# Two transformer layers: causal and masked-window attention, gated feed-forward, layer normalisation

A Trainium2 kernel in raw Bass, and a series of changes to it. Each change is traced through the code, then its result is given.

The kernel runs two layers over 2048 tokens, each as a projection, an attention block and a feed-forward block. Attention works through eight groups of four heads: `pe` computes scores, `dve` takes row maxima, `pe` recomputes shifted scores transposed, `act` exponentiates them into a two-slot `prob`, `pool` zeroes the masked cells with `affine_select`, and `pe` multiplies by staged values from the three-slot `vst`. Work on `prob` goes by quads, one block of key rows by one half of the query columns for four heads. Counting semaphores such as `exp_done`, `masked`, `values_done` and `v_staged` order the engines, and `pool` waits on its own counts wherever its eight cores could meet on the same partitions. The first and last group are written out, and on `pe` and `act` the six between run in a register loop of two trips.

## The inputs

The reference program's inputs, by name, type and shape:

~~~text
L0_attn_x: float32 [2, 1024, 256]
L0_attn_w_qkv: float32 [256, 768]
L0_attn_w_out: float32 [256, 256]
L0_attn_b_out: float32 [256]
L0_ffn_W_up: float32 [1024, 256]
L0_ffn_W_gate: float32 [1024, 256]
L0_ffn_W_down: float32 [256, 1024]
L1_attn_Wq: float32 [256, 256]
L1_attn_Wkv: float32 [256, 128]
L1_attn_Wo: float32 [256, 256]
L1_attn_bo: float32 [256]
L1_ffn_w_gate: float32 [1024, 256]
L1_ffn_w_up: float32 [1024, 256]
L1_ffn_w_down: float32 [256, 1024]
~~~

## The kernel

This version passes the check below. Parts that the changes do not touch are left out, as marked.

~~~python
from contextlib import ExitStack
import numpy as np
import concourse.bass as bass
from concourse import mybir
ALU = mybir.AluOpType
ACT = mybir.ActivationFunctionType
AX = mybir.AxisListType
F32 = mybir.dt.float32
F32R = mybir.dt.float32r
BF16 = mybir.dt.bfloat16
P = 128
B, T, D = 2, 1024, 256
TOK = B * T
NT = TOK // P
TB = T // P
KD = D // P
H, HD = 16, 16
HG = 4
NG = H // HG
N = B * NG
E = 1024
KE = E // P
CH = 512
NC = TOK // CH
RING = 4
CT = CH // P
WIN, GLOB = 32, 64
PARTS = 3
Q_PART = (0, 0, 0, 1, 1, 2)
K_PART = (0, 1, 2, 0, 1, 0)
NPAIR = len(Q_PART)
BUFS = 3
NPOS = 9
LN_EPS = 1e-5
QUANT_EPS = 1e-8
# ... lines 36 to 40 left out
    def __init__(self, index):
        self.index = index
        self.first_row = 0 if index == 0 else NPOS
        self.score_rows = self.first_row + NPAIR * HD
        self.rows = self.score_rows + 2
        self.key_sets = HG if index == 0 else 3
        self.kv_width = D if index == 0 else D // HG
def maximum_columns(layer, qt):
    return (0, (qt + 1) * P) if layer.index == 0 else (GLOB, T)
def cut(lo, hi):
    return [(a, min(b, hi)) for a, b in ((max(lo, c), c + CH) for c in range(0, T, CH)) if a < min(b, hi)]
def score_steps(qt):
    i0 = qt * P
    turn = max(GLOB, i0 + WIN)
    steps = [("left", a, b, 0) for a, b in cut(GLOB, turn)]
    steps += [("right", a, b, 0) for a, b in cut(turn, T)]
    steps += [("turn", a, b, 0) for a, b in cut(turn, i0 + 3 * WIN)]
    steps += [("band", a, b, a - (i0 - WIN)) for a, b in cut(max(GLOB, i0 - WIN), min(T, i0 + P + WIN))]
    return sorted(steps, key=lambda s: s[1] // CH)
def key_tile(layer, kt):
    if layer.index == 0:
        return kt * P, P
    j0 = GLOB + kt * P
    return j0, min(P, T - j0)
def columns_of(layer, half, kt):
    lo, hi = half * CH, (half + 1) * CH
    return (max(lo, kt * P), hi) if layer.index == 0 else (max(lo, GLOB), hi)
def quads_of(layer):
    return [(half, kt) for half in range(2) for kt in range(TB)
            if columns_of(layer, half, kt)[0] < columns_of(layer, half, kt)[1]]
def mask_pieces(layer, half, kt):
    lo, hi = columns_of(layer, half, kt)
    j0, rows = key_tile(layer, kt)
    if layer.index == 0:
        pieces = [(0, P, j0, j0 + P, 1, 0)]
    else:
        pieces = [(r, r + GLOB, j0 + r + GLOB * s - WIN, j0 + r + GLOB * s + WIN, 2 * s - 1, WIN + 1)
                  for r in range(0, rows, GLOB) for s in range(2)]
    pieces = [(r0, r1, max(a, lo), min(b, hi), side, far) for r0, r1, a, b, side, far in pieces]
    return [piece for piece in pieces if piece[2] < piece[3]]
# ... lines 81 to 129 left out
def project(nc, sem, sb, K, L, dram, prep):
# ... lines 131 to 157 left out
    NW = 3 * D if i == 0 else D + 2 * L.kv_width
    with ExitStack() as st:
# ... lines 160 to 179 left out
        def is_q(m):
            return m < KD
        def rows_of(m):
            return P if i == 0 or is_q(m) else L.kv_width
        def sent_before(u, k):
            return len(range(k, u, RING))
# ... lines 186 to 223 left out
        if i == 0:
            @block.gpsimd
            def _(pool):
                nc.gpsimd.memset(K.ones[:], 1.0).then_inc(ones_set, 1)
                nc.gpsimd.memset(K.power[:], -0.5).then_inc(ones_set, 1)
                pool.wait_ge(x_loaded[NC - 1], 16)
                for j, wt in enumerate(dram.ffn[0]):
                    wt = wt.rearrange("(k p) n -> p k n", p=P)
                    pool.dma_start(wf[:, j, :].rearrange("p (k n) -> p k n", k=wt.shape[1]), wt
                                   ).then_inc(ffn_loaded, 16)
                pool.dma_start(K.identb[:], dram.identb).then_inc(const_loaded, 16)
                pool.dma_start(K.tri[:], dram.tri).then_inc(const_loaded, 16)
                pool.dma_start(K.band[:], dram.band).then_inc(const_loaded, 16)
                for j in range(2):
                    pool.dma_start(K.bias[:, j, :], dram.bias[j].to_broadcast((P, D))).then_inc(const_loaded, 16)
                pool.wait_ge(const_loaded, 16 * 5)
        @block.scalar
        def _(act):
# ... lines 242 to 253 left out
            def second_part(u):
                r = rows_of(units[u][1])
                act.wait_ge(rest1, u + 1)
                nc.scalar.copy(part[u % RING][0:r, 1, :], rest[0:r, u % RING, :]).then_inc(part2, 1)
# ... lines 258 to 295 left out
            def scaled(c):
                if c >= 1:
                    dve.wait_ge(xt_full, turns.index((c - 1, 1, 1)) + 1)
                for t in range(CT):
                    nc.vector.tensor_scalar(xc[:, t, :], x[:, CT * c + t, :], cw[:, 3, CT * c + t:CT * c + t + 1],
                                            None, ALU.mult).then_inc(xc_ready, 1)
# ... lines 302 to 308 left out
            def third_part(u):
                r = rows_of(units[u][1])
                dve.wait_ge(part2, u + 1)
                nc.vector.tensor_tensor(part[u % RING][0:r, 2, :], rest[0:r, u % RING, :], part[u % RING][0:r, 1, :],
                                        ALU.subtract).then_inc(part3, 1)
# ... lines 314 to 350 left out
        def _(pe):
            if i == 0:
                pe.wait_ge(ident_loaded, 16)
            for n, (c, s, k) in enumerate(turns):
# ... lines 355 to 360 left out
                for j in range(CT):
                    src = xc[:, j, k * P:(k + 1) * P] if s else x[:, CT * c + j, k * P:(k + 1) * P]
                    last = nc.tensor.transpose(ps[:, n % 2, j * P:(j + 1) * P], src, ident[:])
                last.then_inc(xt_full, 1)
            pe.wait_ge(xt_act, len(turns) // 2)
            pe.wait_ge(xt_dve, len(turns) // 2)
            pe.wait_ge(w_loaded, 16 * (1 + i))
            for what, u in order:
                if what == "v":
# ... lines 370 to 383 left out
                    else:
                        pe.wait_ge(vt_done, 3 * (u + 1))
                        for t in range(TB):
                            j0 = GLOB + t * P
                            last = nc.tensor.transpose(ps[:, 6 + u, t * HG * HD:(t + 1) * HG * HD],
                                                       vt[L.kv_width:P, u, j0:j0 + P],
                                                       ident[L.kv_width:P, L.kv_width:P])
                    last.then_inc(v_full, 1)
                    continue
                b, m, c = units[u]
# ... lines 394 to 400 left out
                for k in range(KD):
                    last = nc.tensor.matmul(ps[:, 2 + u % 4, :], w[:, k, m * P:(m + 1) * P],
                                            src[:, k, t0:t0 + CH], start=(k == 0), stop=(k == KD - 1))
                last.then_inc(proj_full, 1)
class Operands:
    def __init__(self, nc, sem, K, L, dram):
        tag = str(L.index)
        self.K, self.L, self.dram = K, L, dram
        self.loaded = [sem(f"operands_loaded{tag}{k}") for k in range(BUFS)]
        self.const_rows = [sem(f"constant_rows{tag}{k}") for k in range(2)]
        self.sent = [sem(f"parts_sent{tag}{k}") for k in range(RING)]
        self.loads = 2 * NPAIR + L.index
        self.consts = 1 + L.index
    def constants(self, sp, buf):
        L, kop, kpos = self.L, self.K.kop, self.dram.kpos
        sp.dma_start(kop[L.score_rows:L.rows, buf, :, :],
                     kpos[NPOS - 2:NPOS, 0:1, :].to_broadcast((2, L.key_sets, T))).then_inc(self.const_rows[buf // (BUFS - 1)], 16)
        if L.index == 1:
            sp.dma_start(kop[0:NPOS, buf, :, :], kpos).then_inc(self.const_rows[buf // (BUFS - 1)], 16)
    def load(self, sp, n):
        L, qop, kop, buf = self.L, self.K.qop, self.K.kop, n % BUFS
# ... lines 422 to 431 left out
def attend(nc, sem, sb, K, L, dram, prep):
# ... lines 433 to 437 left out
    NU, NX, NQ = HG * TB, HG * len(quads), len(quads)
    last_quad = [max(q for q in range(NQ) if quads[q][0] == half) for half in range(2)]
    operands, qop, kop = K.operands, K.qop, K.kop
    loaded = operands.loaded
    S_BANK, T_BANK, O_BANK, SIDE = 0, 4, 6, 7
    turn_loaded = sem("turning_operand_loaded") if i == 1 else None
    fills = sem("constants_filled" + tag)
    FILLS = 2 + 2 * i
    v_staged = sem("v_staged" + tag)
    residual = prep.residual
    s_full = sem("s_full" + tag)
    max_done = sem("max_done" + tag)
# ... lines 450 to 454 left out
    w_loaded = sem("ffn_loaded1") if i == 1 else None
    pieces = [mask_pieces(L, *quad) for quad in quads]
    upto = [sum(len(p) for p in pieces[:q + 1]) for q in range(len(quads))]
    w_cut = sem("ffn_weights_cut") if i == 1 else None
    t_full = sem("t_full" + tag)
    exp_done = sem("exp_done" + tag)
    masked = sem("masked" + tag)
    values_done = sem("values_done" + tag)
    evicted = sem("evicted" + tag)
    o_turned = sem("o_turned" + tag)
    o_rec = sem("o_rec" + tag)
    normed = prep.normed
    with ExitStack() as st:
        turn = sb(st, "qturn", [P, HG, T], BF16) if i == 1 else None
        v_heads = HG if i == 0 else 1
        vst = sb(st, "vst" + tag, [P, BUFS, TB + i, v_heads, 2 * HD], F32)
        prob = sb(st, "prob" + tag, [P, 2, HG, CH], F32)
        wf = K.staging
        negm = sb(st, "negm" + tag, [P, NU], F32)
        mpart = sb(st, "mpart" + tag, [P, 2, P // 2], BF16)
        mrow = sb(st, "mrow" + tag, [P, P], BF16)
        ot = sb(st, "ot" + tag, [P, CH], F32)
        rec = sb(st, "rec" + tag, [P, 2, CT * HG], F32)
        first = plan(L, False, True, False, False)
        start = plan(L, False, True, True, False)
        steady = plan(L, True, True, True, False)
        final = with_preparation(plan(L, True, False, True, True), NQ)
        def all_groups(eng, step):
            step(0, 0, start)
            with eng.Fori(0, (N - 2) // BUFS) as turn_:
                for r in range(BUFS):
                    step(turn_ * BUFS + (r + 1), (r + 1) % BUFS, steady)
            step(N - 1, (N - 1) % BUFS, final)
        block = st.enter_context(nc.Block())
        @block.sync
        def _(sp):
            def load_turn(n):
                sp.dma_start(turn[0:NPOS, :, :], dram.qturn[n]).then_inc(turn_loaded, 16)
            def send_rows(n):
                sp.wait_ge(m_copied, n + 1)
                if i == 1 and n + 1 < N:
                    load_turn(n + 1)
                for k in range(2):
                    sp.dma_start(qop[RS + k:RS + k + 1, n % BUFS, :, :].rearrange("o h t -> o (h t)"),
                                 mrow[k * P // 2:k * P // 2 + NU, :]).then_inc(m_sent, 16)
            if i == 1:
# ... lines 501 to 503 left out
            for k in range(RING):
                sp.wait_ge(operands.sent[k], K.parts_in_dram[k])
            operands.constants(sp, BUFS - 1)
            operands.load(sp, BUFS - 1)
            sp.dma_start(prep.wo[:], dram.wo[i].rearrange("(k p) n -> p k n", p=P)).then_inc(prep.wo_loaded, 16)
            send_rows(0)
# ... lines 510 to 514 left out
            for n in range(N - 1):
                if 1 <= n <= N - BUFS:
                    sp.wait_ge(values_done, n * NQ)
                    operands.load(sp, n - 1 + BUFS)
                send_rows(n + 1)
        @block.gpsimd
        def _(pool):
            if i == 1:
                nc.gpsimd.memset(turn[:], 0.0).then_inc(fills, 1)
                pool.wait_ge(fills, 1)
            nc.gpsimd.memset(mpart[:], 0.0).then_inc(fills, 1)
            nc.gpsimd.memset(vst[:], 1.0).then_inc(fills, 1)
            if i == 1:
                pool.wait_ge(fills, 3)
                nc.gpsimd.memset(vst[GLOB:P, :, TB, :, :], 0.0).then_inc(fills, 1)
            pool.wait_ge(fills, FILLS)
            def stage(n, buf):
                if i == 0:
                    nc.gpsimd.tensor_copy(vst[:, buf, :, :, 0:HD],
                                          K.v_all[:, one(n), :, :].rearrange("p o t (h d) -> p (o t) h d", h=HG)
                                          ).then_inc(v_staged, 1)
                else:
                    nc.gpsimd.tensor_copy(vst[:, buf, 0:TB, 0, 0:HD],
                                          K.v_all[:, one(n), :, :].rearrange("p o t d -> p (o t) d")
                                          ).then_inc(v_staged, 1)
                    nc.gpsimd.tensor_copy(vst[0:GLOB, buf, TB:TB + 1, 0, 0:HD], K.v_all[0:GLOB, one(n), TB - 1, :]
                                          ).then_inc(v_staged, 1)
            def step(group, buf, steps):
                for what, k, later in steps:
                    n = group + later
                    if what == "exp":
                        quad = k // HG
                    if what == "exp" and k % HG == HG - 1 and pieces[k // HG]:
                        j0 = key_tile(L, quads[k // HG][1])[0]
                        pool.wait_ge(exp_done, n * NX + (k + 1))
                        for m, (r0, r1, a, b, side, far) in enumerate(pieces[k // HG]):
                            before = n * upto[-1] + upto[k // HG] - len(pieces[k // HG]) + m
                            if i == 1 and before > 0:
                                pool.wait_ge(masked, before)
                            cells = prob[r0:r1, k // HG % 2, :, a % CH:a % CH + b - a]
                            nc.gpsimd.affine_select(out=cells, in_=cells, pattern=[[0, HG], [side, b - a]],
                                                    compare_op=ALU.is_ge, fill=zero, base=side * (a - j0 - r0) - far,
                                                    channel_multiplier=-side).then_inc(masked, 1)
                    elif what == "stage":
                        if steps is not start:
                            pool.wait_ge(values_done, group * NQ)
                        if i == 1:
                            pool.wait_ge(masked, group * upto[-1] + upto[1])
                        stage(n, (buf + 1) % BUFS)
                        pool.wait_ge(v_staged, (n + 1) * (1 + i))
                    elif what == "inverse":
                        if i == 1:
                            pool.wait_ge(masked, group * upto[-1] + upto[quad])
                        prep.inverse(pool, k, 0)
                        pool.wait_ge(prep.rstd[0], k + 1)
            zero = nc.gpsimd.to_reg(0.0)
            stage(0, 0)
            for t in range(NT):
                nc.gpsimd.tensor_tensor(K.x[:, t, :], K.x[:, t, :], K.bias[:, i, :], ALU.add).then_inc(residual, 1)
            pool.wait_ge(residual, NT)
            pool.wait_ge(v_staged, 1 + i)
            step(0, 0, start)
            for n in range(1, N - 1):
                step(n, n % BUFS, steady)
            step(N - 1, (N - 1) % BUFS, final)
        def score_banks(u):
            return ps[:, S_BANK + 2 * (u % 2):S_BANK + 2 * (u % 2) + 2, :].rearrange("p a c -> p (a c)")
        @block.vector
        def _(dve):
            def step(group, buf, steps):
                for what, k, later in steps:
                    n = group + later
                    if what == "max":
                        lo, hi = maximum_columns(L, k % TB)
                        dve.wait_ge(s_full, n * NU + (k + 1))
                        nc.vector.tensor_reduce(negm[:, k:k + 1], score_banks(k)[:, lo:hi], AX.X, ALU.max,
                                                negate=True).then_inc(max_done, 1)
                    elif what == "rows":
                        dve.wait_ge(max_done, n * NU + NU)
                        if steps is first:
                            dve.wait_ge(fills, FILLS)
                        nc.vector.tensor_copy(mpart[:, 0, 0:NU], negm[:]).then_inc(m_high, 1)
                        dve.wait_ge(m_high, n + 1)
                        nc.vector.tensor_tensor(mpart[:, 1, 0:NU], negm[:], mpart[:, 0, 0:NU],
                                                ALU.subtract).then_inc(m_cut, 1)
                        dve.wait_ge(m_turned, n + 1)
                        if steps is not first:
                            dve.wait_ge(m_sent, n * 32)
                        nc.vector.tensor_copy(mrow[:], ps[:, SIDE, :].bitcast(BF16)[:, 0:P]).then_inc(m_copied, 1)
                    elif what == "norm":
                        dve.wait_ge(o_turned, n * 2 + (k + 1))
                        if k == 1:
                            dve.wait_ge(normed, n * 2 + 1)
                        side = ps[:, SIDE, :].rearrange("p (a d) -> p a d", d=2 * HD)
                        nc.vector.reciprocal(rec[:, k, :], side[:, :, HD]).then_inc(o_rec, 1)
                        dve.wait_ge(o_rec, n * 2 + (k + 1))
                        nc.vector.tensor_tensor(
                            attn[:, one(n), k * CT:(k + 1) * CT, :].rearrange("p o t (h d) -> p (o t) h d", h=HG),
                            side[:, :, 0:HD].rearrange("p (t h) d -> p t h d", h=HG),
                            rec[:, k, :].rearrange("p (t h) -> p t h", h=HG).unsqueeze(3)
                            .to_broadcast((P, CT, HG, HD)), ALU.mult,
                        ).then_inc(normed, 1)
                    elif what == "cut":
                        j, cols = k // 2, slice(k % 2 * E, (k % 2 + 1) * E)
                        dve.wait_ge(w_loaded, 16 * (j + 1))
                        nc.vector.tensor_copy(K.wffn[:, j, 0, cols], wf[:, cols]).then_inc(w_cut, 1)
                        dve.wait_ge(w_cut, 2 * k + 1)
                        nc.vector.tensor_tensor(K.wffn[:, j, 1, cols], wf[:, cols],
                                                K.wffn[:, j, 0, cols].bitcast(F32), ALU.subtract).then_inc(w_cut, 1)
                    elif what in Preparation.STEPS:
                        prep.dve(dve, what, k)
# ... lines 626 to 628 left out
        def _(act):
            def step(group, buf, steps):
                for what, k, later in steps:
                    n = group + later
                    if what == "exp":
                        half, kt = quads[k // HG]
                        lo, hi = columns_of(L, half, kt)
                        rows = key_tile(L, kt)[1]
                        q = k // HG
                        if k % HG == 0 and (q >= 2 or steps is not start):
                            act.wait_ge(values_done, n * NQ + (q - 1))
                        act.wait_ge(t_full, n * NX + (k + 1))
                        nc.scalar.activation(prob[0:rows, q % 2, k % HG, lo % CH:lo % CH + hi - lo],
                                             ps[0:rows, T_BANK + k % 2, lo % CH:lo % CH + hi - lo],
                                             ACT.Exp).then_inc(exp_done, 1)
                    elif what == "evict":
                        act.wait_ge(values_done, n * NQ + (last_quad[k] + 1))
                        if k == 1:
                            act.wait_ge(o_turned, n * 2 + 1)
                        nc.scalar.copy(ot[:], ps[:, O_BANK, :]).then_inc(evicted, 1)
                    elif what in Preparation.STEPS:
                        prep.act(act, what, k)
            all_groups(act, step)
        @block.tensor
        def _(pe):
            def score(u, par):
                h, qt = u // TB, u % TB
                i0 = qt * P
                S = score_banks(u)
                q = qop[0:RS, par, h, i0:i0 + P]
                def mm(a, b, lhs, rhs, start):
                    return nc.tensor.matmul(S[:, a:b], lhs, rhs, start=start, stop=True, skip_group_check=True)
                if i == 0:
                    for a, b in cut(0, i0 + P):
                        mm(a, b, q, kop[0:RS, par, h, a:b], True)
                    return mm(i0, i0 + P, identb[:], tri[:], False)
                begun = set()
                for what, a, b, off in score_steps(qt):
                    start = a // CH not in begun
                    begun.add(a // CH)
                    if what == "band":
                        last = mm(a, b, identb[:], band[:, off:off + b - a], start)
                    elif what == "turn":
                        last = mm(a, b, turn[0:RS, h, i0:i0 + P], kop[0:RS, par, 0, a:b], start)
                    else:
                        last = mm(a, b, q, kop[0:RS, par, 0 if what == "left" else 1, a:b], start)
                return last
            def shifted(k, par):
                half, kt = quads[k // HG]
                h = k % HG
                lo, hi = columns_of(L, half, kt)
                j0, rows = key_tile(L, kt)
                q = qop[0:RA, par, h, :]
                def mm(a, b, lhs, rhs, start):
                    return nc.tensor.matmul(ps[0:rows, T_BANK + k % 2, a % CH:a % CH + b - a], lhs, rhs, start=start,
                                            stop=True, skip_group_check=True)
                if i == 0:
                    return mm(lo, hi, kop[0:RA, par, h, j0:j0 + P], q[:, lo:hi], True)
                start = True
                for v, a, b in ((1, 0, j0 + WIN), (2, j0 + WIN, j0 + 3 * WIN), (0, j0 + 3 * WIN, T)):
                    a, b = max(a, lo), min(b, hi)
                    if a < b:
                        last = mm(a, b, kop[0:RA, par, v, j0:j0 + rows], q[:, a:b], start)
                        start = False
                return last
            def values(qd, par):
                half, kt = quads[qd]
                lo, hi = columns_of(L, half, kt)
                vt_ = kt if key_tile(L, kt)[1] == P else TB
                opening = qd == 0 or quads[qd - 1][0] != half
                uniform = opening and i == 1 and half == 0
                if uniform:
                    for t in range(TB):
                        for h in range(HG):
                            nc.tensor.matmul(ps[32 * h:32 * h + 32, O_BANK, 0:GLOB], vst[:, par, t, 0, :],
                                             K.ones[:, 0:GLOB], start=(t == 0), stop=True, skip_group_check=True)
                for h in range(HG):
                    last = nc.tensor.matmul(ps[32 * h:32 * h + 32, O_BANK, lo % CH:lo % CH + hi - lo],
                                            vst[:, par, vt_, h % v_heads, :],
                                            prob[:, qd % 2, h, lo % CH:lo % CH + hi - lo],
                                            start=opening and not uniform, stop=True, skip_group_check=True)
                return last
            def step(group, buf, steps):
                for what, k, later in steps:
                    n = group + later
                    b = (buf + later) % BUFS
                    if what == "max":
                        if k == 0:
                            if steps is first:
                                pe.wait_ge(operands.const_rows[0], 16 * operands.consts * (BUFS - 1))
                            elif steps is steady:
                                pe.wait_ge(operands.const_rows[1], 16 * operands.consts)
                            pe.wait_ge(loaded[b], times_used(n, b) * (16 * operands.loads))
                            if i == 1:
                                pe.wait_ge(turn_loaded, n * 16 + 16)
                        if steps is not first or k >= 2:
                            pe.wait_ge(max_done, n * NU + (k - 1))
                        score(k, b).then_inc(s_full, 1)
                    elif what == "rows":
                        pe.wait_ge(m_cut, n + 1)
                        if steps is not first:
                            pe.wait_ge(normed, n * 2 - 1)
                        nc.tensor.transpose(ps[:, SIDE, :].bitcast(BF16)[:, 0:P],
                                            mpart[:].rearrange("p k u -> p (k u)"), identb[:]).then_inc(m_turned, 1)
                    elif what == "exp":
                        if k == 0:
                            pe.wait_ge(m_sent, n * 32 + 32)
                            pe.wait_ge(v_staged, (n + 1) * (1 + i))
                        if k >= 2 or steps is not start:
                            pe.wait_ge(exp_done, n * NX + (k - 1))
                        shifted(k, b).then_inc(t_full, 1)
                    elif what == "values":
                        half = quads[k][0]
                        if k > 0 and half != quads[k - 1][0]:
                            pe.wait_ge(evicted, n * 2 + 1)
                        elif k == 0 and steps is not start:
                            pe.wait_ge(evicted, n * 2)
                        pe.wait_ge(exp_done, n * NX + HG * (k + 1))
                        if pieces[k]:
                            pe.wait_ge(masked, n * upto[-1] + upto[k])
                        values(k, b).then_inc(values_done, 1)
                    elif what == "norm":
                        pe.wait_ge(evicted, n * 2 + (k + 1))
                        if k == 1 and not (steps is final and later == 0):
                            pe.wait_ge(m_copied, n + 2)
                        elif k == 1 or steps is not start:
                            pe.wait_ge(normed, n * 2 + k)
                        else:
                            pe.wait_ge(m_copied, 1)
                        for j in range(CT):
                            last = nc.tensor.transpose(ps[:, SIDE, j * P:(j + 1) * P], ot[:, j * P:(j + 1) * P],
                                                       ident[:])
                        last.then_inc(o_turned, 1)
                    elif what in Preparation.STEPS:
                        prep.pe(pe, what, k)
            used = [0] * BUFS
            def times_used(n, b):
                return used[b]
            for b in range(BUFS):
                used[b] = 1
            step(-1, -1, first)
            step(0, 0, start)
            with pe.Fori(0, (N - 2) // BUFS) as turn_:
                for r in range(BUFS):
                    used[(r + 2) % BUFS] = turn_ + (1 + (r + 2) // BUFS)
                    step(turn_ * BUFS + (r + 1), (r + 1) % BUFS, steady)
            step(N - 1, (N - 1) % BUFS, final)
class Preparation:
    STEPS = ("gather", "turn_attn", "copy_attn", "project", "add", "inverse", "normalise", "turn_x", "high", "low")
# ... lines 778 to 804 left out
    def bank(self, c, k):
        return self.K.ps[:, (0, 2, 6, 6)[c] + k, :]
    def dve(self, dve, what, c):
# ... lines 808 to 823 left out
        elif what == "add":
            dve.wait_ge(self.residual, NT)
            for half in range(2):
                t0 = CT * c + 2 * half
# ... lines 828 to 838 left out
    def mean_and_variance(self, dve, c, second):
        nc, x = self.nc, self.K.x
        for t in range(CT * c, CT * c + CT):
            dve.wait_ge(self.added[second], t // 2 + 1)
            nc.vector.bn_stats(self.stats[:, second, t, :], x[:, t, :]).then_inc(self.stat[second], 1)
        for t in range(CT * c, CT * c + CT):
            dve.wait_ge(self.stat[second], t + 1)
            nc.vector.bn_aggr(self.mv[:, second, t, :], self.stats[:, second, t, :]).then_inc(self.mean_done[second], 1)
    def normalise(self, dve, c, second):
        nc, x = self.nc, self.K.x
        dve.wait_ge(self.rstd[second], c + 1)
        for t in range(CT * c, CT * c + CT):
            nc.vector.tensor_scalar(x[:, t, :], x[:, t, :], self.mv[:, second, t, 0:1],
                                    self.inv[:, second, 1, t:t + 1], ALU.subtract, ALU.mult
                                    ).then_inc(self.normal[second], 1)
    def inverse(self, pool, c, second):
        nc = self.nc
        tiles = slice(CT * c, CT * c + CT)
        pool.wait_ge(self.mean_done[second], CT * (c + 1))
        nc.gpsimd.tensor_scalar(self.inv[:, second, 0, tiles], self.mv[:, second, tiles, 1], LN_EPS, 0.0, ALU.add,
                                ALU.add).then_inc(self.eps_done[second], 1)
        pool.wait_ge(self.eps_done[second], c + 1)
        nc.gpsimd.tensor_tensor(self.inv[:, second, 1, tiles], self.inv[:, second, 0, tiles], self.K.power[:],
                                ALU.pow).then_inc(self.rstd[second], 1)
    def act(self, act, what, c):
        nc = self.nc
        if what == "high":
            if c >= 2:
                act.wait_ge(self.gate_full, KE * (c - 1))
            for k in range(KD):
                act.wait_ge(self.n_full, c * KD + k + 1)
                nc.scalar.copy(self.xs[:, c % 2, 0, k, :], self.bank(c, k)).then_inc(self.n_hi, 1)
    def pe(self, pe, what, c):
        nc, K = self.nc, self.K
        if what == "turn_attn":
# ... lines 874 to 876 left out
            for k in range(KD):
                for j in range(CT):
                    last = nc.tensor.transpose(self.bank(c, k)[:, j * P:(j + 1) * P], self.ag[:, j, k * P:(k + 1) * P],
                                               K.ident[:])
                last.then_inc(self.a_full, 1)
        elif what == "project":
            if c == 0:
                pe.wait_ge(self.wo_loaded, 16)
            pe.wait_ge(self.a_done, KD * (c + 1))
            for half in range(2):
                for j in range(2 * half, 2 * half + 2):
                    for k in range(KD):
                        last = nc.tensor.matmul(self.bank(c, half)[:, (j % 2) * D:(j % 2 + 1) * D],
                                                self.at[:, k, j * P:(j + 1) * P], self.wo[:, k, :],
                                                start=(k == 0), stop=(k == KD - 1))
                last.then_inc(self.y_full, 1)
        elif what == "turn_x":
            pe.wait_ge(self.normal[0], CT * (c + 1))
            for k in range(KD):
                for j in range(CT):
                    last = nc.tensor.transpose(self.bank(c, k)[:, j * P:(j + 1) * P],
                                               K.x[:, CT * c + j, k * P:(k + 1) * P], K.ident[:])
                last.then_inc(self.n_full, 1)
def feed_forward(nc, sem, sb, K, L, dram, prep):
    i = L.index
# ... lines 902 to 917 left out
    with ExitStack() as st:
# ... lines 919 to 929 left out
            def _(sp):
                for c in range(NC):
                    sp.wait_ge(prep.normal[1], CT * (c + 1))
                    sp.dma_start(out_dst[:, CT * c:CT * c + CT, :], x[:, CT * c:CT * c + CT, :]).then_inc(stored, 16)
                sp.wait_ge(stored, 16 * NC)
        @block.gpsimd
        def _(pool):
            for u in range(NC * KE):
                c, e = u // KE, u % KE
                pool.wait_ge(h_hi, u + 1)
                nc.gpsimd.tensor_tensor(hs[:, e, 1, :], hf[:, u % 2, :], hs[:, e, 0, :].bitcast(F32),
                                        ALU.subtract).then_inc(h_lo, 1)
                for what, k in between.get(u, ()):
                    if what == "inverse":
                        prep.inverse(pool, k, 0)
                if e == 3 and c >= 1:
                    prep.inverse(pool, c - 1, 1)
            prep.inverse(pool, NC - 1, 1)
        @block.scalar
        def _(act):
            def round_hidden(u):
                c, e = u // KE, u % KE
                act.wait_ge(hid, u + 1)
                if c >= 1 and e == 0:
                    act.wait_ge(down_full, 2 * c)
                nc.scalar.copy(hs[:, e, 0, :], hf[:, u % 2, :]).then_inc(h_hi, 1)
# ... lines 956 to 968 left out
            def add_second(c):
                for half in range(2):
                    t0 = CT * c + 2 * half
                    dst = x[:, t0:t0 + 2, :].rearrange("p t d -> p (t d)")
                    dve.wait_ge(down_full, 2 * c + half + 1)
                    nc.vector.scalar_tensor_tensor(out=dst, in0=ps[:, 4 + half, :],
                                                   scalar=K.scales[:, 2:3] if i == 0 else 1.0, in1=dst,
                                                   op0=ALU.mult, op1=ALU.add).then_inc(prep.added[1], 1)
                prep.mean_and_variance(dve, c, 1)
# ... lines 978 to 995 left out
        def _(pe):
            def unit(u):
# ... lines 998 to 1000 left out
                for which, weights, full in ((0, wup, up_full), (1, wgate, gate_full)):
# ... lines 1002 to 1004 left out
                    for k in range(KD):
                        for a, b in pairs:
# ... lines 1007 to 1010 left out
                            n += 1
                    last.then_inc(full, 1)
                for what, k in between.get(u, ()):
                    prep.pe(pe, what, k)
            def down(c):
                pe.wait_ge(h_lo, KE * (c + 1))
                for half in range(2):
                    if c >= 1:
                        pe.wait_ge(prep.added[1], 2 * (c - 1) + half + 1)
                    for j in range(2 * half, 2 * half + 2):
                        n = 0
                        for e in range(KE):
                            for a, b in pairs:
# ... lines 1024 to 1026 left out
                                n += 1
                    last.then_inc(down_full, 1)
            unit(0)
            unit(1)
# ... lines 1031 to 1034 left out
def one(n):
    return slice(n, n + 1) if isinstance(n, int) else bass.ds(n, 1)
def build(nc, dram):
    layers = (Layer(0), Layer(1))
    dram.q_parts = [nc.dram_tensor(f"q_parts{i}", (PARTS, N, HD, HG * T), BF16, kind="Internal").ap()
                    for i in range(2)]
    dram.k_parts = [nc.dram_tensor(f"k_parts{i}", (PARTS, N, HD, (HG, 1)[i] * T), BF16, kind="Internal").ap()
                    for i in range(2)]
    with ExitStack() as top:
        def sb(stack, name, shape, dt):
            return stack.enter_context(nc.sbuf_tensor(name, shape, dt))
        def sem(name):
            return top.enter_context(nc.semaphore(name))
        K = Chip()
        K.ps = top.enter_context(nc.psum_tensor("ps", [P, 8, CH], F32))
# ... lines 1050 to 1058 left out
        for L in layers:
            with ExitStack() as layer:
# ... lines 1061 to 1064 left out
                with ExitStack() as values:
                    K.v_all = sb(values, f"v_all{L.index}", [P, N, TB, L.kv_width // NG], F32)
                    K.qop = sb(values, f"qop{L.index}", [P, BUFS, HG, T], BF16)
                    K.kop = sb(values, f"kop{L.index}", [P, BUFS, L.key_sets, T], BF16)
                    K.operands = Operands(nc, sem, K, L, dram)
                    project(nc, sem, sb, K, L, dram, prep)
                    attend(nc, sem, sb, K, L, dram, prep)
                feed_forward(nc, sem, sb, K, L, dram, prep)
def bf16_bits(a):
    u = np.ascontiguousarray(a, np.float32).view(np.uint32)
    return ((u + 0x7FFF + ((u >> 16) & 1)) >> 16).astype(np.uint16)
def three_parts(a):
    parts = []
    for _ in range(PARTS):
        p = (bf16_bits(a).astype(np.uint32) << 16).view(np.float32)
        parts.append(p)
        a = a - p
    return parts
def constants():
    r = np.arange(P)
    tri = np.where(r[None, :] > r[:, None], -1e30, 0.0)
    c = np.arange(P + 2 * WIN)
    band = np.where(np.abs(c[None, :] - WIN - r[:, None]) <= WIN, -1e9, 0.0)
    pos = np.arange(T)
    high, low, unit = (pos // P * P).astype(np.float32), (pos % P).astype(np.float32), np.ones(T, np.float32)
    left = np.stack([high] * 3 + [low] * 3 + [unit] * 3)
    mixed = np.where(((pos - GLOB) // GLOB) % 2 == 0, 1.0, -1.0).astype(np.float32)
    kpos = np.stack([left, -left, left * mixed], axis=1)
    slopes = np.float32(2.0 ** (-(2.0 ** -(np.log2(H) - 3.0)))) ** np.arange(1, H + 1, dtype=np.float32)
    s = three_parts(slopes)
    g = three_parts(-(slopes[:, None] * pos[None, :].astype(np.float32)))
    qpos = np.stack([np.broadcast_to(a[:, None], (H, T)) for a in (*s, *s)] + g).astype(np.float32)
    late = (pos % P >= P // 2).astype(np.float32)
    def by_group(a):
        a = a.reshape(NPOS, NG, HG, T).transpose(1, 0, 2, 3)
        return np.concatenate([a] * B)
    return {
        "ident": np.eye(P, dtype=np.float32), "identb": bf16_bits(np.eye(P)),
        "tri": bf16_bits(tri), "band": bf16_bits(band), "kpos": bf16_bits(kpos),
        "qpos": bf16_bits(by_group(qpos)), "qturn": bf16_bits(by_group(2.0 * qpos * late)),
    }
def kernel(**inputs):
    import concourse.bacc as bacc
    from concourse.bass_utils import run_bass_kernel_spmd as run
    a = {k: np.asarray(v) for k, v in inputs.items()}
    def head_minor(w):
        blocks = [w[:, j:j + D].reshape(D, NG, HG, HD).transpose(0, 1, 3, 2).reshape(D, D)
                  for j in range(0, min(w.shape[1], 2 * D), D)]
        return np.concatenate(blocks + [w[:, 2 * D:]], axis=1)
    arrays = {
        "x": a["L0_attn_x"].reshape(TOK, D),
        "w_qkv0": head_minor(a["L0_attn_w_qkv"]), "w_out0": a["L0_attn_w_out"], "b_out0": a["L0_attn_b_out"].reshape(1, D),
        "up0": a["L0_ffn_W_up"].T, "gate0": a["L0_ffn_W_gate"].T, "down0": a["L0_ffn_W_down"].T,
        "w_q1": head_minor(a["L1_attn_Wq"]), "w_kv1": a["L1_attn_Wkv"], "w_out1": a["L1_attn_Wo"],
        "b_out1": a["L1_attn_bo"].reshape(1, D),
        "gate1": a["L1_ffn_w_gate"].T, "up1": a["L1_ffn_w_up"].T, "down1": a["L1_ffn_w_down"].T,
        **constants(),
    }
    arrays = {k: np.ascontiguousarray(v) for k, v in arrays.items()}
    nc = bacc.Bacc("TRN2", target_bir_lowering=False, num_devices=1)
    t = {k: nc.dram_tensor("in_" + k, v.shape, mybir.dt.from_np(v.dtype), kind="ExternalInput").ap()
         for k, v in arrays.items()}
    t = {k: v.bitcast(BF16) if v.dtype == mybir.dt.uint16 else v for k, v in t.items()}
    out = nc.dram_tensor("out", (TOK, D), F32, kind="ExternalOutput").ap()
    dram = Dram()
    dram.x, dram.out = t["x"], out
    dram.ident, dram.identb, dram.tri, dram.band = t["ident"], t["identb"], t["tri"], t["band"]
    dram.kpos, dram.qpos, dram.qturn = t["kpos"], t["qpos"], t["qturn"]
    dram.wq, dram.wkv = (t["w_qkv0"], t["w_q1"]), t["w_kv1"]
    dram.wo, dram.bias = (t["w_out0"], t["w_out1"]), (t["b_out0"], t["b_out1"])
    dram.ffn = ((t["up0"], t["gate0"], t["down0"]), (t["gate1"], t["up1"], t["down1"]))
    build(nc, dram)
    r = run(nc, [{"in_" + k: v for k, v in arrays.items()}], core_ids=[0])
    return r.results[0]["out"].reshape(B, T, D)
~~~

## The check

Each version is built for the chip and then run in the instruction-level simulator with its race detector on. The run must end, and the outputs must be finite and agree with the reference within bounds. A version can fail by a data race (a PSUM bank conflict among them), a semaphore race, a deadlock, NaN or inf, wrong values, a read of memory that it has not written, or a refusal by the build. The simulator fills memory that was never written with NaN and refuses most reads of bytes that still belong to an earlier tile.

## Change 1, to the kernel above

~~~diff
--- before.py
+++ after.py
@@ -547,10 +547,7 @@
                     if what == "exp" and k % HG == HG - 1 and pieces[k // HG]:
                         j0 = key_tile(L, quads[k // HG][1])[0]
                         pool.wait_ge(exp_done, n * NX + (k + 1))
-                        for m, (r0, r1, a, b, side, far) in enumerate(pieces[k // HG]):
-                            before = n * upto[-1] + upto[k // HG] - len(pieces[k // HG]) + m
-                            if i == 1 and before > 0:
-                                pool.wait_ge(masked, before)
+                        for r0, r1, a, b, side, far in pieces[k // HG]:
                             cells = prob[r0:r1, k // HG % 2, :, a % CH:a % CH + b - a]
                             nc.gpsimd.affine_select(out=cells, in_=cells, pattern=[[0, HG], [side, b - a]],
                                                     compare_op=ALU.is_ge, fill=zero, base=side * (a - j0 - r0) - far,
~~~

The change removes the wait on `masked` that `pool` made before each `affine_select` in layer 1 after the first, so the pieces of a quad are issued back to back. Two things are to be checked: whether the `cells` of `prob` written by selects in flight together are disjoint, and whether the `masked` count that `pe` awaits before `values` covers every piece of that quad.

For quad 0 of layer 1, `mask_pieces` gives rows 0:64 with columns 64:96 and 96:160, and rows 64:128 with columns 96:160 and 160:224. Every pair differs in rows or in columns, and later quads repeat the pattern, clipped to their half of the columns. Quad q+1 uses the other half of `prob`. The exponentials of quad q+2 return to this half only after `values_done` of n * NQ + q + 1, so `values` of quad q has finished. Selects in flight together are disjoint.

Each piece increments `masked` once, and `pe` awaits `n * upto[-1] + upto[k]`: 4 for quad 0, 8 for quad 1. Each core finishes its share of one instruction before the next, and an instruction completes when all eight cores have (the Trainium skill, GPSIMD Engine Reference). Increments therefore arrive in issue order, and a count of 8 includes the eighth select.

Rows 0:64 and 64:128 are both served by cores 0 to 3. Only full-height instructions bring cores 4 to 7 onto partitions 64 to 127, and `stage`, `inverse` and the residual additions keep their waits.

Verdict: it passes the check.

Result: the version passed the check.

## Change 2, to the kernel above

~~~diff
--- before.py
+++ after.py
@@ -690,6 +690,10 @@
                     if a < b:
                         last = mm(a, b, kop[0:RA, par, v, j0:j0 + rows], q[:, a:b], start)
                         start = False
+                a, b = max(j0 - WIN, lo), min(j0 + P + WIN, hi)
+                if a < b:
+                    off = a - (j0 - WIN)
+                    last = mm(a, b, identb[:, 0:rows], band[:, off:off + b - a], False)
                 return last
             def values(qd, par):
                 half, kt = quads[qd]
@@ -744,8 +748,6 @@
                         elif k == 0 and steps is not start:
                             pe.wait_ge(evicted, n * 2)
                         pe.wait_ge(exp_done, n * NX + HG * (k + 1))
-                        if pieces[k]:
-                            pe.wait_ge(masked, n * upto[-1] + upto[k])
                         values(k, b).then_inc(values_done, 1)
                     elif what == "norm":
                         pe.wait_ge(evicted, n * 2 + (k + 1))
~~~

The change adds a `band` matmul to layer 1's scores in `shifted` and removes `pe`'s wait on `masked` before `values` in both layers. Two things are to be checked: whether the added matmul accumulates on exactly the scores to be masked, and whether every access of `prob` by `values` and `affine_select` is still ordered without that wait.

In layer 1 the added matmul puts `band[r, off + c]` on key row r. With `off = a - (j0 - WIN)`, the entry is -1e9 exactly where query and key differ by at most 32. The select keeps a cell when `side` times that difference is at least 33, so both mask the same cells. The earlier `mm` calls cover lo to hi, so a matmul with start `False` accumulates there. In layer 0, `shifted` returns inside `if i == 0:` and adds nothing.

In layer 0, quad 0, `act` fills slot 0 of `prob` with four exponentials. `pool` waits for `exp_done` 4, then rewrites columns 0:128 of all four heads in place. `values(0, ...)` reads columns 0:512 of the same slot, and with the `masked` wait gone `pe` also waits only for `exp_done` 4. One count releases both, and nothing orders the read after the select's write: a data race on `prob`.

On a chip the causal mask can be missed. `values_done` also ceases to prove the selects finished before `act` refills the slot at quad 2, but `values` of quad 0 comes earlier.

Verdict: it fails with a data race.

Result: the version failed with a data race.

~~~text
RaceCondition: Single-core race (core 0)
READ(prob0) without proper synchronization with prior op WRITE(prob0) which is Pool instruction #35, but this READ is only synchronized with Pool instructions through #17.
Prior Instruction I-653 :  PL TensorScalarAffineSelect wait:S[exp_done0]>=4 out=[dt.float32@prob0_set:[[4096, 128], [512, 4], [1, 128]]] in=[R[Pool_zero], dt.float32@prob0_set:[[4096, 128], [512, 4], [1, 128]]] base=0 pattern=[[0, 4], [1, 128]] channel_multiplier=-1 compare_op=AluOpType.is_ge fill_value=nan  update:S[masked0]++1
Current Instruction I-2699 :  PE Matmult wait:S[exp_done0]>=4 out=[dt.float32@ps_set+3072:[[4096, 32], [1, 512]]] in=[dt.float32@prob0_set:[[4096, 128], [1, 512]], dt.float32@vst0_set:[[3072, 128], [1, 32]]] start_tensor_calc=True stop_tensor_calc=True tile_size=(128, 32) tile_position=(0, 0) 
~~~

## Change 3, on top of change 1

~~~diff
--- before.py
+++ after.py
@@ -542,8 +542,6 @@
             def step(group, buf, steps):
                 for what, k, later in steps:
                     n = group + later
-                    if what == "exp":
-                        quad = k // HG
                     if what == "exp" and k % HG == HG - 1 and pieces[k // HG]:
                         j0 = key_tile(L, quads[k // HG][1])[0]
                         pool.wait_ge(exp_done, n * NX + (k + 1))
@@ -555,21 +553,13 @@
                     elif what == "stage":
                         if steps is not start:
                             pool.wait_ge(values_done, group * NQ)
-                        if i == 1:
-                            pool.wait_ge(masked, group * upto[-1] + upto[1])
                         stage(n, (buf + 1) % BUFS)
-                        pool.wait_ge(v_staged, (n + 1) * (1 + i))
                     elif what == "inverse":
-                        if i == 1:
-                            pool.wait_ge(masked, group * upto[-1] + upto[quad])
                         prep.inverse(pool, k, 0)
-                        pool.wait_ge(prep.rstd[0], k + 1)
             zero = nc.gpsimd.to_reg(0.0)
             stage(0, 0)
             for t in range(NT):
                 nc.gpsimd.tensor_tensor(K.x[:, t, :], K.x[:, t, :], K.bias[:, i, :], ALU.add).then_inc(residual, 1)
-            pool.wait_ge(residual, NT)
-            pool.wait_ge(v_staged, 1 + i)
             step(0, 0, start)
             for n in range(1, N - 1):
                 step(n, n % BUFS, steady)
~~~

The change removes `pool`'s remaining waits on its own `masked`, `v_staged`, `rstd[0]` and `residual` counts in the attention block, keeping its waits on other engines. Two things are to be checked: whether `values_done` alone orders each rewrite of a `vst` slot after its earlier accesses, and whether `masked` and `v_staged` still prove their data complete with several `pool` instructions outstanding.

For group g, `stage` writes slot (g+1) % 3 of `vst`, last used by group g-2. `pool.wait_ge(values_done, group * NQ)` counts every `values` of groups 0 to g-1, and in `start` slot 1 holds only fills already awaited. The rewrites are ordered. Pool cores run in order and an instruction completes when all eight are done, so `masked` and `v_staged` still count in issue order.

What decides is which core serves which partitions. A full-height residual addition has core 4 read partitions 64 to 79 of `x`. Layer 1's third piece of quad 0 takes rows 64:128 of `prob`, which cores 0 to 3 serve, so core 0 reads partitions 64 to 79. Nothing synchronises the cores between consecutive instructions (the Trainium skill, GPSIMD Engine Reference).

Before that select `pool` waits only for `exp_done` 4. That count leads back through `t_full` to `pe`'s wait for `v_staged` 2, the two copies of `stage(0, 0)`. The 16 additions follow those copies and stay unproven, so the last addition and this select can put two cores on one block: a race. Later `stage` and `inverse` calls are exposed too, but quad 0 comes first.

Verdict: it fails with a data race.

Result: the version failed with a data race.

~~~text
RaceCondition: Serialization hazard (Pool instruction with Q7 core 4 reading SBUF partitions 64-79 then Pool instruction with Q7 core 0 reading SBUF partitions 64-79): the earlier instruction is Pool instruction #175 and engine Pool is only synchronized with Pool instructions through #159 when the current instruction issues; two Q7 cores both reading, or both writing, the same 16 SBUF partitions at the same time can corrupt data and hang the Pool engine (seen on trn2 hardware). Make the Pool engine wait for the earlier instruction's completion before it issues the current one.
Earlier instruction:
I-6485 :  PL TensorTensor out=[dt.float32@x_set+3840:[[4096, 128], [1, 256]]] in=[dt.float32@x_set+3840:[[4096, 128], [1, 256]], dt.float32@bias_set+256:[[512, 128], [1, 256]]] op=AluOpType.add  update:S[residual1]++1
Current instruction:
[cut]
~~~
